# A change to a kernel

A Trainium2 kernel in raw Bass for eight cores. Each change is traced through the code before it is run; then its result is given, and at the end why.

## The inputs

From the reference program:

~~~python
kernel_name = 'mk_recurrent_d1_jaxref_4096_0382c7'
def setup_inputs(seed: int = 0):
    np.random.seed(seed)
    _w = jnp.asarray
    def _L0_attn_setup():
        import math
        import jax, jax.numpy as jnp
        import numpy as np
        NUM_HEADS = 32
        NUM_KV_HEADS = 8
        HEAD_DIM = 128
        ROPE_THETA = 10000.0
        def rotate_half(x):
            x1, x2 = jnp.split(x, 2, axis=-1)
            return jnp.concatenate((-x2, x1), axis=-1)
        def rope_cos_sin(seq_len, dim, dtype):
            pos = jnp.arange(seq_len, dtype=jnp.float32)[:, None]
            freqs = jnp.exp(-jnp.arange(0, dim, 2, dtype=jnp.float32) * (math.log(ROPE_THETA) / dim))
            ang = pos * freqs
            cos = jnp.concatenate([jnp.cos(ang), jnp.cos(ang)], axis=-1)
            sin = jnp.concatenate([jnp.sin(ang), jnp.sin(ang)], axis=-1)
            return (cos[:, None, :].astype(dtype), sin[:, None, :].astype(dtype))
        key = jax.random.key(seed)
        k1, k2, k3, k4, k5 = jax.random.split(key, 5)
        B, S, Hd = (1, 2048, 4096)
        kv_dim = NUM_KV_HEADS * HEAD_DIM
        s = 0.02
        return {'hidden_states': jax.random.normal(k1, (B, S, Hd), jnp.float32), 'Wq': jax.random.normal(k2, (Hd, Hd), jnp.float32) * s, 'Wk': jax.random.normal(k3, (kv_dim, Hd), jnp.float32) * s, 'Wv': jax.random.normal(k4, (kv_dim, Hd), jnp.float32) * s, 'Wo': jax.random.normal(k5, (Hd, Hd), jnp.float32) * s}
    _L0_attn_in = _L0_attn_setup()
    def _L0_ffn_setup():
        import jax, jax.numpy as jnp
        import numpy as np
        LORA_R = 16
        SCALE = 16.0 / np.sqrt(16.0)
        NUM_EXPERTS = 4
        TOP_K = 2
        IN_F = 4096
        OUT_F = 4096
        key = jax.random.key(seed)
        k_x, k_a, k_b, k_r = jax.random.split(key, 4)
        x = jax.random.normal(k_x, (2, 2048, IN_F), dtype=jnp.float32)
        A = jax.random.normal(k_a, (NUM_EXPERTS, LORA_R, IN_F), dtype=jnp.float32) * (1.0 / np.sqrt(IN_F))
        B = jax.random.normal(k_b, (NUM_EXPERTS, OUT_F, LORA_R), dtype=jnp.float32) * 0.02
        Wr = jax.random.normal(k_r, (NUM_EXPERTS, IN_F), dtype=jnp.float32) * 0.02
        return {'x': x, 'A': A, 'B': B, 'Wr': Wr}
    _L0_ffn_in = _L0_ffn_setup()
    _d = {
        "L0_attn_hidden_states": _L0_attn_in["hidden_states"],
        "L0_attn_Wq": _L0_attn_in["Wq"],
        "L0_attn_Wk": _L0_attn_in["Wk"],
        "L0_attn_Wv": _L0_attn_in["Wv"],
        "L0_attn_Wo": _L0_attn_in["Wo"],
        "L0_ffn_A": _L0_ffn_in["A"],
        "L0_ffn_B": _L0_ffn_in["B"],
        "L0_ffn_Wr": _L0_ffn_in["Wr"],
    }
    _x0 = _d["L0_attn_hidden_states"]
    _d["L0_attn_hidden_states"] = jax.random.normal(jax.random.fold_in(jax.random.key(seed), 1), (8, 2048, 4096), dtype=_x0.dtype)
    del _x0
    return _d
~~~

## The kernel

This version passes the check below. Parts that the changes do not touch are left out, as marked.

~~~python
import math
from contextlib import ExitStack
import numpy as np
import concourse.bass as bass
import concourse.mybir as mybir
from concourse.bass_utils import run_bass_kernel_spmd
F32 = mybir.dt.float32
BF16 = mybir.dt.bfloat16
AF = mybir.ActivationFunctionType
ALU = mybir.AluOpType
AX = mybir.AxisListType
S = 2048
H = 4096
NHB = H // 128
NQH = 32
NKV = 8
TC = 512
NC = S // TC
NOB = NQH + 2 * NKV
INV_H = 1.0 / H
ISD = 1.0 / math.sqrt(128.0)
OBS = [("K", 0, 0), ("V", 0, 0)]
for _g in range(NKV):
    OBS += [("Q", _g, 0), ("Q", _g, 1)]
    if _g + 1 < NKV:
        OBS += [("K", _g + 1, 0), ("Q", _g, 2), ("V", _g + 1, 0), ("Q", _g, 3)]
    else:
        OBS += [("Q", _g, 2), ("Q", _g, 3)]
PU = [(o, c) for c in range(NC) for o in (0, 1)] + [(o, c) for o in range(2, NOB) for c in range(NC)]
NPU = len(PU)
LAST_PU = {o: p for p, (o, c) in enumerate(PU)}
PU_OF = {(OBS[o], c): p for p, (o, c) in enumerate(PU)}
NSLOT = 4 * NPU
START = 2 * NC
def ob_block(ob):
    kind, g, n = ob
    return {"Q": 4 * g + n, "K": NQH + g, "V": NQH + NKV + g}[kind]
CHUNKS = []
for _h in range(NQH):
    for _i in range(16):
        if _i < 8:
            CHUNKS.append((_h, _i, 0, _i + 1, True))
        else:
            CHUNKS.append((_h, _i, 0, 8, False))
            CHUNKS.append((_h, _i, 1, _i + 1 - 8, True))
NCHK = len(CHUNKS)
HALVES = [(h, j, b) for h in range(NQH) for j in range(4) for b in range(1 if j < 2 else 2)]
HALF_OF = {x: n for n, x in enumerate(HALVES)}
UNITS = [(h, j) for h in range(NQH) for j in range(4)]
T_LAG = 3
EV_LAG = 4
FIRST_SLOT = 46
LAST_GROUP = 672
def slot_of(s):
    if s < LAST_GROUP:
        return FIRST_SLOT + s
    return FIRST_SLOT + LAST_GROUP + (2 * (s - LAST_GROUP)) // 3
STEPS = {}
for _s in range(NCHK + 8):
    STEPS.setdefault(slot_of(_s), []).append(_s)
LAST_CHUNK = {}
for _s, (_h, _i, _b, _n, _e) in enumerate(CHUNKS):
    LAST_CHUNK[(_h, _i // 4, _b)] = _s
    LAST_CHUNK[(_h, _i // 4)] = _s
PV_AT = {}
for _n, (_h, _j, _b) in enumerate(HALVES):
    PV_AT.setdefault(LAST_CHUNK[(_h, _j)] + EV_LAG + _b, []).append(_n)
OEV_AT = {}
for _u, (_h, _j) in enumerate(UNITS):
    OEV_AT.setdefault(LAST_CHUNK[(_h, _j)] + EV_LAG + (1 if _j < 2 else 2), []).append(_u)
OLOAD_AT = {}
for _c in range(NC):
    _u = min(u for s, us in OEV_AT.items() for u in us if slot_of(s) > 4 * (NPU - NC + _c + 1))
    OLOAD_AT.setdefault(_u, []).append(_c)
def on_scalar(s):
    return s % 2 == 1
MAX_CNT, MIN_CNT, EA_CNT, CMB_CNT = [], [], [], []
TEVD_CNT, TEVA_CNT = [], []
_mx = _mn = _ea = _cm = _td = _ta = 0
for _s, (_h, _i, _b, _n, _e) in enumerate(CHUNKS):
    _mx += 1
    _mn += _b
    _ea += _b
    if _e:
        _cm += 1 + _b
    if on_scalar(_s):
        _ta += 1
    else:
        _td += 1
    MAX_CNT.append(_mx)
    MIN_CNT.append(_mn)
    EA_CNT.append(_ea)
    CMB_CNT.append(_cm)
    TEVD_CNT.append(_td)
    TEVA_CNT.append(_ta)
ROPE_CNT, VT_CNT = [], []
_r = _v = 0
for _o, _c in PU:
# ... lines 99 to 104 left out
NROPE, NVT = _r, _v
def build_nc():
    nc = bass.Bass("TRN2", target_bir_lowering=False)
    st = ExitStack()
    xC = nc.dram_tensor("xC", [NC, 128, NHB * TC], F32, kind="ExternalInput")
    xT = nc.dram_tensor("xT", [H, S], F32, kind="ExternalInput")
    Wblk = nc.dram_tensor("Wblk", [NOB, 128, 4096], F32, kind="ExternalInput")
    Wo_blk = nc.dram_tensor("Wo_blk", [32, 128, 4096], F32, kind="ExternalInput")
    aw_in = nc.dram_tensor("aw_blk", [128, NHB * 68], F32, kind="ExternalInput")
    bc_in = nc.dram_tensor("bcat", [64, 4096], F32, kind="ExternalInput")
    cn_in = nc.dram_tensor("consts", [128, 512], F32, kind="ExternalInput")
    cf_in = nc.dram_tensor("cf32", [128, 32], F32, kind="ExternalInput")
    tg_in = nc.dram_tensor("trig", [128, 4096], F32, kind="ExternalInput")
    outT = nc.dram_tensor("outT", [H, S], F32, kind="ExternalOutput")
    OTs = nc.dram_tensor("OTs", [NC, 128, NQH * TC], BF16, kind="Internal")
    M2s = nc.dram_tensor("M2s", [64, S], BF16, kind="Internal")
    def sem(name):
        return st.enter_context(nc.semaphore(name))
    def sb(ctx, name, shape, dt):
        return ctx.enter_context(nc.sbuf_tensor(name, shape, dt))
# ... lines 125 to 128 left out
    ident = const_sb[:, 0:128]
# ... lines 130 to 134 left out
    with ExitStack() as p1:
        trig = sb(p1, "trig_sb", [128, 2 * S], BF16)
        qraw = [sb(p1, f"qraw{i}", [128, TC], BF16) for i in range(2)]
        rot = sb(p1, "rot", [128, TC], BF16)
        kt0 = sb(p1, "kt0", [128, S], BF16)
        vt0 = sb(p1, "vt0", [128, 16, 128], BF16)
        negm = sb(p1, "negm", [128, 8], F32)
        shift = sb(p1, "shift", [128, 8], F32)
        den = sb(p1, "den", [128, 8], F32)
        ea = sb(p1, "ea", [128, 8], F32)
        dsum = sb(p1, "dsum", [128, 8], F32)
        rden = sb(p1, "rden", [128, 8], F32)
        with ExitStack() as p1b:
            kt1 = sb(p1b, "kt1", [128, S], BF16)
            vt1 = sb(p1b, "vt1", [128, 16, 128], BF16)
            qring = [sb(p1b, f"qring{i}", [128, TC], BF16) for i in range(8)]
            pr = [sb(p1b, f"pr{i}", [128, 1024], BF16) for i in range(4)]
            ptt = [sb(p1b, f"ptt{i}", [128, 8, TC], BF16) for i in range(2)]
            ost = [sb(p1b, f"ost{i}", [128, TC], BF16) for i in range(2)]
        with ExitStack() as p0:
            sq = [sb(p0, f"sq{i}", [128, 4096], BF16) for i in range(2)]
            mean = sb(p0, "mean", [128, TC], F32)
            var = sb(p0, "var", [128, TC], F32)
            lnv = sb(p0, "lnv", [128, TC], F32)
# ... lines 159 to 173 left out
    kt, vt = [kt0, kt1], [vt0, vt1]
# ... lines 175 to 180 left out
    def psums(*shapes):
        with ExitStack() as ps:
            return [ps.enter_context(nc.psum_tensor(n, s, d)) for n, s, d in shapes]
    pp0, pp1, ps0, ps1, p_pt, p_o = psums(
        ("pp0", [128, TC], F32), ("pp1", [128, TC], F32), ("ps0", [128, 1024], F32), ("ps1", [128, 1024], F32),
        ("p_pt", [128, 1024], BF16), ("p_o", [128, TC], F32))
    p_pr, p_s = [pp0, pp1], [ps0, ps1]
    _a, _b, sx0, sy0, sx1, sy1, p_g, p_aw = psums(
        ("pu0", [128, TC], F32), ("pu1", [128, TC], F32), ("sx0", [128, TC], F32), ("sy0", [128, TC], F32),
        ("sx1", [128, TC], F32), ("sy1", [128, TC], F32), ("p_g", [128, TC], F32), ("p_aw", [128, TC], F32))
# ... lines 191 to 205 left out
    s_proj, s_pev, s_rot, s_rope, s_vt, s_vev = (
        sem(n) for n in ("s_proj", "s_pev", "s_rot", "s_rope", "s_vt", "s_vev"))
    s_qk, s_max, s_min, s_exp, s_ea, s_sum2, s_rec, s_scale, s_t, s_tevd, s_teva, s_pv, s_oev = (
        sem(n) for n in ("s_qk", "s_max", "s_min", "s_exp", "s_ea", "s_sum2", "s_rec", "s_scale", "s_t", "s_tevd",
                         "s_teva", "s_pv", "s_oev"))
# ... lines 211 to 225 left out
    def wait_transpose_bank(t, use):
        was = use_before[use]
        if was is None:
            return
        kind, k = was
        if kind == "V":
            t.wait_ge(s_vev, VT_CNT[k])
        elif on_scalar(k):
            t.wait_ge(s_teva, TEVA_CNT[k])
        else:
            t.wait_ge(s_tevd, TEVD_CNT[k])
    def pe_sums(t, c):
        if c >= 2:
            t.wait_ge(s_mv, 3 * (c - 1))
        for q in range(4):
            n = 4 * c + q
            t.wait_ge(s_sq, n + 1)
            for k in range(8):
                hb = 8 * q + k
                t.matmul(p_sx[c % 2][:], ones, xn[c][:, hb * TC:(hb + 1) * TC], start=(hb == 0), stop=(hb == NHB - 1))
                mm = t.matmul(p_sy[c % 2][:], ones, sq[n % 2][:, k * TC:(k + 1) * TC],
                              start=(hb == 0), stop=(hb == NHB - 1))
            mm.then_inc(s_sum, 1)
    def pe_quarter(t, p, k):
        o, c = PU[p]
        if k == 0:
            if c == 0:
                t.wait_ge(d_w[o % 2], 16 * (o // 2 + 1))
            if p < START and o == 0:
                t.wait_ge(s_xn, 8 * (c + 1))
            if p >= 2:
                t.wait_ge(s_pev, p - 1)
        for hb in range(8 * k, 8 * k + 8):
            mm = t.matmul(p_pr[p % 2][:], wg[o % 2][:, hb * 128:(hb + 1) * 128], xn[c][:, hb * TC:(hb + 1) * TC],
                          start=(hb == 0), stop=(hb == NHB - 1))
        if k == 3:
            mm.then_inc(s_proj, 1)
    def pe_transpose_v(t, p):
        t.wait_ge(s_pev, p + 1)
        wait_transpose_bank(t, ("V", p))
        for b in range(4):
            mm = t.transpose(p_pt[:, b * 128:(b + 1) * 128], qraw[p % 2][:, b * 128:(b + 1) * 128], ident)
        mm.then_inc(s_vt, 1)
    def pe_router(t, c):
        if c == 0:
            t.wait_ge(d_aw, 16)
        else:
            t.wait_ge(s_mid2, c)
        for hb in range(NHB):
            mm = t.matmul(p_aw[0:68, :], aw[:, hb * 68:(hb + 1) * 68], xn[c][:, hb * TC:(hb + 1) * TC],
                          start=(hb == 0), stop=(hb == NHB - 1))
        mm.then_inc(s_aw, 1)
    def pe_logits(t, c):
        t.wait_ge(s_lgt, c + 1)
        if c >= 1:
            t.wait_ge(s_vev, c)
        for b in range(4):
            mm = t.transpose(p_g[:, b * 4:(b + 1) * 4], lgt[0:4, b * 128:(b + 1) * 128], eye4)
        mm.then_inc(s_lgp, 1)
    def pe_gates(t, c):
        t.wait_ge(s_gch, 12 * (c + 1))
        for b in range(4):
            mm = t.matmul(p_g[0:64, b * 128:(b + 1) * 128], gx[:, b * 64:(b + 1) * 64], ident4, start=True, stop=True)
        mm.then_inc(s_gp, 1)
    def pe_start(t):
        t.wait_ge(d_const, 16)
        t.wait_ge(d_cf, 16)
        pe_sums(t, 0)
        pe_sums(t, 1)
        for c in range(NC):
            for k in range(4):
                pe_quarter(t, 2 * c, k)
            pe_router(t, c)
            pe_logits(t, c)
            for k in range(4):
                pe_quarter(t, 2 * c + 1, k)
            pe_gates(t, c)
            if c + 2 < NC:
                pe_sums(t, c + 2)
            t.wait_ge(s_g4, c + 1)
            pe_transpose_v(t, 2 * c + 1)
    def pe_scores(t, s):
        h, i, b, nb, end = CHUNKS[s]
        g, qi = h // 4, 4 * h + i // 4
        if s >= 2:
            t.wait_ge(s_exp, s - 1)
        if i % 4 == 0 and b == 0:
            t.wait_ge(s_rope, ROPE_CNT[PU_OF[(("Q", g, h % 4), i // 4)]])
        lhs = qring[qi % 8][:, (i % 4) * 128:(i % 4 + 1) * 128]
        n = nb * 128
        for x in range(0, n, 512):
            w = min(512, n - x)
            diag = end and x + w == n
            mm = t.matmul(p_s[s % 2][:, x:x + w], lhs, kt[g % 2][:, b * 1024 + x:b * 1024 + x + w],
                          start=True, stop=not diag)
            if diag:
                mm = t.matmul(p_s[s % 2][:, n - 128:n], ident, maskneg, start=False, stop=True)
        mm.then_inc(s_qk, 1)
    def pe_transpose(t, s):
        h, i, b, nb, end = CHUNKS[s]
        t.wait_ge(s_scale, s + 1)
        wait_transpose_bank(t, ("T", s))
        for k in range(nb):
            mm = t.transpose(p_pt[:, k * 128:(k + 1) * 128], pr[s % 4][:, k * 128:(k + 1) * 128], ident)
        mm.then_inc(s_t, 1)
    def pe_values(t, n):
        h, j, b = HALVES[n]
        g, u = h // 4, UNITS.index((h, j))
        last = LAST_CHUNK[(h, j, b)]
        before = last - 1 if j < 2 else last - 2
        for s in (before, last):
            if on_scalar(s):
                t.wait_ge(s_teva, TEVA_CNT[s])
            else:
                t.wait_ge(s_tevd, TEVD_CNT[s])
        if b == 0 and u >= 1:
            t.wait_ge(s_oev, u)
        if b == 0 and h % 4 == 0:
            t.wait_ge(s_vev, VT_CNT[PU_OF[(("V", g, 0), j)]])
        nkb = 4 * j + 4
        for kb in range(8 * b, min(nkb, 8 * b + 8)):
            v0 = max(0, kb - 4 * j) * 128
            mm = t.matmul(p_o[:, v0:TC], vt[g % 2][:, kb, :], ptt[n % 2][:, kb - 8 * b, v0:TC],
                          start=(kb == 0), stop=(kb == nkb - 1))
        mm.then_inc(s_pv, 1)
    def pe_output(t):
        t.wait_ge(s_oev, len(UNITS))
        t.wait_ge(s_exp, NCHK)
        t.wait_ge(d_bcat, 16)
        t.wait_ge(d_mids, 16)
        for nb in range(32):
            o = NOB + nb
            t.wait_ge(d_w[o % 2], 16 * (o // 2 + 1))
            for c in range(NC):
                k = 4 * nb + c
                if nb == 0:
                    t.wait_ge(d_o[2 * c], 16)
                    t.wait_ge(d_o[2 * c + 1], 16)
                if k >= 4:
                    t.wait_ge(s_mul, k - 3)
                t.matmul(p_dl[k % 4][:], bcat[0:64, nb * 128:(nb + 1) * 128], mids[0:64, c * TC:(c + 1) * TC],
                         start=True, stop=True).then_inc(s_dl, 1)
                for h in range(NQH):
                    mm = t.matmul(p_st[k % 4][:], wg[o % 2][:, h * 128:(h + 1) * 128], xn[c][:, h * TC:(h + 1) * TC],
                                  start=(h == 0), stop=(h == NQH - 1))
                mm.then_inc(s_st, 1)
    def pe_program(t):
        pe_start(t)
        for sl in range(4 * START, max(STEPS) + 1):
            if sl in vt_at:
                pe_transpose_v(t, vt_at[sl])
            if sl < NSLOT:
                pe_quarter(t, sl // 4, sl % 4)
            for s in STEPS.get(sl, []):
                if s < NCHK:
                    pe_scores(t, s)
                for n in PV_AT.get(s, []):
                    pe_values(t, n)
                if 0 <= s - T_LAG < NCHK:
                    pe_transpose(t, s - T_LAG)
        pe_output(t)
    def act_squares(a, c, quarters):
        for q in quarters:
            n = 4 * c + q
            a.wait_ge(d_x[n], 16)
            if n >= 2:
                a.wait_ge(s_sum, n - 1)
            a.activation(sq[n % 2][:], xn[c][:, 8 * q * TC:8 * (q + 1) * TC], AF.Square).then_inc(s_sq, 1)
    def act_rstd(a, c):
        a.wait_ge(s_mv, 3 * (c + 1))
        a.activation(lnv[:], var[:], AF.Ln, bias=EPS_c).then_inc(s_ln, 1)
        a.wait_ge(s_ln, c + 1)
        if c >= 2:
            a.wait_ge(s_xn, 8 * (c - 1))
        a.activation(rstd[c % 2][:], lnv[:], AF.Exp, scale=-0.5).then_inc(s_rstd, 1)
    def act_evict_projection(a, p):
        o, c = PU[p]
        a.wait_ge(s_proj, p + 1)
        if p >= 2:
            if OBS[PU[p - 2][0]][0] == "V":
                a.wait_ge(s_vt, VT_CNT[p - 2])
            else:
                a.wait_ge(s_rope, ROPE_CNT[p - 2])
        if OBS[o][0] == "Q":
            a.activation(qraw[p % 2][:], p_pr[p % 2][:], AF.Copy, scale=ISD).then_inc(s_pev, 1)
        else:
            a.copy(qraw[p % 2][:], p_pr[p % 2][:]).then_inc(s_pev, 1)
    def act_logits(a, c):
        a.wait_ge(s_aw, c + 1)
        if c >= 1:
            a.wait_ge(s_lgp, c)
        a.copy(lgt[0:4, :], p_aw[64:68, :]).then_inc(s_lgt, 1)
    def act_gate_exp(a, c):
        a.wait_ge(s_gch, 12 * c + 8)
        a.activation(dl[:], dl[:], AF.Exp).then_inc(s_gexp, 1)
    def act_gates(a, c):
        a.wait_ge(s_gp, c + 1)
        if c >= 1:
            a.wait_ge(s_mid2, c)
        a.copy(g4[:], p_g[0:64, :]).then_inc(s_g4, 1)
    def act_start(a):
        a.wait_ge(d_cf, 16)
# ... lines 428 to 430 left out
        act_rstd(a, 1)
        for c in range(NC):
            if c + 2 < NC:
                act_squares(a, c + 2, (0, 1))
            act_evict_projection(a, 2 * c)
            act_logits(a, c)
            act_gate_exp(a, c)
            act_evict_projection(a, 2 * c + 1)
            act_gates(a, c)
            if c + 2 < NC:
                act_squares(a, c + 2, (2, 3))
                act_rstd(a, c + 2)
    def act_evict_transposed(a, s):
        h, i, b, nb, end = CHUNKS[s]
        n = HALF_OF[(h, i // 4, b)]
        a.wait_ge(s_t, s + 1)
        if n >= 2:
            a.wait_ge(s_pv, n - 1)
        r = i % 4
        a.copy(ptt[n % 2][:, 0:nb, r * 128:(r + 1) * 128], p_pt[:, 0:nb * 128]).then_inc(s_teva, 1)
    def act_exp(a, s):
        h, i, b, nb, end = CHUNKS[s]
        k = s % 8
        if b == 0:
            a.wait_ge(s_max, MAX_CNT[s])
            bias = negm[:, k:k + 1]
        else:
            a.wait_ge(s_min, MIN_CNT[s])
            bias = shift[:, k:k + 1]
        if s >= 4:
            a.wait_ge(s_t, s - 3)
        a.activation(pr[s % 4][:, 0:nb * 128], p_s[s % 2][:, 0:nb * 128], AF.Exp, bias=bias,
                     accum_out=den[:, k:k + 1]).then_inc(s_exp, 1)
        if b == 1:
            ka = (s - 1) % 8
            a.activation(ea[:, k:k + 1], negm[:, ka:ka + 1], AF.Exp, bias=bias, scale=-1.0).then_inc(s_ea, 1)
    def act_evict_o(a, u):
        h, j = UNITS[u]
        a.wait_ge(s_pv, HALF_OF[(h, j, 0 if j < 2 else 1)] + 1)
        if u >= 2:
            a.wait_ge(d_ost[u % 2], 16 * (u // 2))
        a.copy(ost[u % 2][:], p_o[:]).then_inc(s_oev, 1)
    def act_output(a):
        for k in range(128):
            a.wait_ge(s_dl, k + 1)
            if k >= 2:
                a.wait_ge(s_mul, k - 1)
            a.activation(gt3[k % 2][:], p_dl[k % 4][:], AF.Silu).then_inc(s_gate, 1)
    def act_program(a):
        act_start(a)
        for sl in range(4 * START, max(STEPS) + 1):
            if sl % 4 == 0 and START < sl // 4 <= NPU:
                act_evict_projection(a, sl // 4 - 1)
            for s in STEPS.get(sl, []):
                for u in OEV_AT.get(s, []):
                    act_evict_o(a, u)
                if 0 <= s - EV_LAG < NCHK and on_scalar(s - EV_LAG):
                    act_evict_transposed(a, s - EV_LAG)
                if s < NCHK:
                    act_exp(a, s)
        act_output(a)
    def dve_mean_var(v, c):
        v.wait_ge(s_sum, 4 * (c + 1))
        if c >= 1:
            v.wait_ge(s_ln, c)
        v.tensor_scalar(mean[:], p_sx[c % 2][:], INV_H, None, ALU.mult).then_inc(s_mv, 1)
        v.wait_ge(s_mv, 3 * c + 1)
        v.tensor_tensor(var[:], mean[:], mean[:], ALU.mult).then_inc(s_mv, 1)
        v.wait_ge(s_mv, 3 * c + 2)
        v.scalar_tensor_tensor(var[:], p_sy[c % 2][:], INV_H, var[:], ALU.mult, ALU.subtract).then_inc(s_mv, 1)
    def dve_normalise(v, c):
        v.wait_ge(s_rstd, c + 1)
        v.scalar_tensor_tensor(nmr[c % 2][:], mean[:], -1.0, rstd[c % 2][:], ALU.mult, ALU.mult).then_inc(s_nmr, 1)
        r_bc = bass.AP(rstd[c % 2], 0, [[TC, 128], [0, 4], [1, TC]])
        n_bc = bass.AP(nmr[c % 2], 0, [[TC, 128], [0, 4], [1, TC]])
        for q in range(8):
            x4 = bass.AP(xn[c], 4 * q * TC, [[NHB * TC, 128], [TC, 4], [1, TC]])
            v.tensor_tensor(x4, x4, r_bc, ALU.mult).then_inc(s_xm, 1)
            if q == 0:
                v.wait_ge(s_nmr, c + 1)
            v.wait_ge(s_xm, 8 * c + q + 1)
            v.tensor_tensor(x4, x4, n_bc, ALU.add).then_inc(s_xn, 1)
    def dve_rotate(v, p):
        o, c = PU[p]
        kind, g, n = OBS[o]
        r = ROPE_CNT[p] - 1
        cos = trig[:, c * TC:(c + 1) * TC]
        q = qraw[p % 2]
        v.wait_ge(s_pev, p + 1)
        if r >= 1:
            v.wait_ge(s_rope, r)
        v.tensor_tensor(rot[0:64, :], q[64:128, :], trig[64:128, S + c * TC:S + (c + 1) * TC], ALU.mult).then_inc(s_rot, 1)
        v.tensor_tensor(rot[64:128, :], q[0:64, :], trig[0:64, S + c * TC:S + (c + 1) * TC], ALU.mult).then_inc(s_rot, 1)
        v.wait_ge(s_rot, 3 * r + 2)
        v.tensor_tensor(q[:], q[:], cos, ALU.mult).then_inc(s_rot, 1)
        if kind == "Q":
            h = 4 * g + n
            dst = qring[(4 * h + c) % 8][:]
            if h >= 2:
                v.wait_ge(s_qk, LAST_CHUNK[(h - 2, c)] + 1)
        else:
            dst = kt[g % 2][:, c * TC:(c + 1) * TC]
            if g >= 2 and c == 0:
                v.wait_ge(s_qk, 96 * (g - 1))
        v.wait_ge(s_rot, 3 * r + 3)
        v.tensor_tensor(dst, q[:], rot[:], ALU.add).then_inc(s_rope, 1)
    def dve_evict_v(v, p):
        o, c = PU[p]
        g = OBS[o][1]
        v.wait_ge(s_vt, VT_CNT[p])
        if g >= 2 and c == 0:
            v.wait_ge(s_pv, 24 * (g - 1))
        v.tensor_copy(vt[g % 2][:, 4 * c:4 * c + 4, :], p_pt[:, 0:TC]).then_inc(s_vev, 1)
    def dve_router(v, c):
        n = 12 * c
        l_e = bass.AP(lg, 0, [[16, 128], [4, 4], [1, 4], [0, 4]])
        l_o = bass.AP(lg, 0, [[16, 128], [4, 4], [0, 4], [1, 4]])
        cmp4 = bass.AP(gcmp, 0, [[64, 128], [16, 4], [4, 4], [1, 4]])
        eq4 = bass.AP(geq, 0, [[64, 128], [16, 4], [4, 4], [1, 4]])
        tri4 = bass.AP(cf_sb, 8, [[32, 128], [0, 4], [1, 16]])
        eq3 = bass.AP(geq, 0, [[64, 128], [16, 4], [1, 16]])
        l3 = bass.AP(lg, 0, [[16, 128], [4, 4], [1, 4]])
        d3 = bass.AP(dl, 0, [[16, 128], [4, 4], [1, 4]])
        max_bc = bass.AP(gmax, 0, [[4, 128], [1, 4], [0, 4]])
        d_bc = bass.AP(dl, 0, [[16, 128], [1, 16], [0, 16]])
        rec_bc = bass.AP(grec, 0, [[4, 128], [1, 4], [0, 64]])
        gx3 = bass.AP(gx, 0, [[256, 128], [16, 16], [1, 16]])
        gx2 = bass.AP(gx, 0, [[256, 128], [64, 4], [1, 64]])
        v.wait_ge(s_lgp, c + 1)
        v.tensor_copy(lg[:], p_g[:, 0:16]).then_inc(s_gch, 1)
        v.wait_ge(s_gch, n + 1)
        v.tensor_tensor(cmp4, l_o, l_e, ALU.is_gt).then_inc(s_gch, 1)
        v.tensor_tensor(eq4, l_o, l_e, ALU.is_equal).then_inc(s_gch, 1)
        v.wait_ge(s_gch, n + 3)
        v.tensor_tensor(eq3, eq3, tri4, ALU.mult).then_inc(s_gch, 1)
        v.wait_ge(s_gch, n + 4)
        v.tensor_tensor(gcmp[:], gcmp[:], geq[:], ALU.add).then_inc(s_gch, 1)
        v.wait_ge(s_gch, n + 5)
        v.reduce_sum(rank[:], bass.AP(gcmp, 0, [[64, 128], [4, 16], [1, 4]]), AX.X).then_inc(s_gch, 1)
        v.reduce_max(gmax[:], l3, AX.X).then_inc(s_gch, 1)
        v.wait_ge(s_gch, n + 7)
        v.tensor_tensor(d3, l3, max_bc, ALU.subtract).then_inc(s_gch, 1)
        v.wait_ge(s_gexp, c + 1)
        v.scalar_tensor_tensor(dl[:], rank[:], 1.5, dl[:], ALU.is_lt, ALU.mult).then_inc(s_gch, 1)
        v.wait_ge(s_gch, n + 9)
        v.reduce_sum(gsum[:], d3, AX.X).then_inc(s_gch, 1)
        v.wait_ge(s_gch, n + 10)
        v.reciprocal(grec[:], gsum[:]).then_inc(s_gch, 1)
        v.wait_ge(s_gch, n + 11)
        d4 = bass.AP(dl, 0, [[16, 128], [4, 4], [1, 4], [0, 16]])
        r4 = bass.AP(grec, 0, [[4, 128], [1, 4], [0, 4], [0, 16]])
        g4d = bass.AP(gx, 0, [[256, 128], [64, 4], [16, 4], [1, 16]])
        if c >= 1:
            v.wait_ge(s_gp, c)
        v.tensor_tensor(g4d, d4, r4, ALU.mult).then_inc(s_gch, 1)
    def dve_mid(v, c):
        v.wait_ge(s_g4, c + 1)
        if c >= 1:
            v.wait_ge(d_mid2, 16 * c)
        v.tensor_tensor(mid2[:], p_aw[0:64, :], g4[:], ALU.mult).then_inc(s_mid2, 1)
    def dve_start(v):
        v.wait_ge(d_cf, 16)
        dve_mean_var(v, 0)
        dve_normalise(v, 0)
        dve_mean_var(v, 1)
        dve_normalise(v, 1)
        v.wait_ge(d_trig, 16)
        for c in range(NC):
            dve_rotate(v, 2 * c)
            dve_router(v, c)
            dve_mid(v, c)
            if c + 2 < NC:
                dve_mean_var(v, c + 2)
            dve_evict_v(v, 2 * c + 1)
            if c + 2 < NC:
                dve_normalise(v, c + 2)
        v.wait_ge(d_mid2, 16 * NC)
    def dve_evict_transposed(v, s):
        h, i, b, nb, end = CHUNKS[s]
        n = HALF_OF[(h, i // 4, b)]
        v.wait_ge(s_t, s + 1)
        if n >= 2:
            v.wait_ge(s_pv, n - 1)
        r = i % 4
        v.tensor_copy(ptt[n % 2][:, 0:nb, r * 128:(r + 1) * 128], p_pt[:, 0:nb * 128]).then_inc(s_tevd, 1)
    def dve_scale(v, s):
        h, i, b, nb, end = CHUNKS[s]
        k, ka = s % 8, (s - 1) % 8
        v.wait_ge(s_exp, s + 1)
        total = den[:, k:k + 1]
        if b == 1:
            v.wait_ge(s_ea, EA_CNT[s])
            v.scalar_tensor_tensor(dsum[:, k:k + 1], den[:, ka:ka + 1], ea[:, k:k + 1], den[:, k:k + 1],
                                   ALU.mult, ALU.add).then_inc(s_sum2, 1)
            v.wait_ge(s_sum2, EA_CNT[s])
            total = dsum[:, k:k + 1]
        row = CMB_CNT[s] - EA_CNT[s]
        v.reciprocal(rden[:, k:k + 1], total).then_inc(s_rec, 1)
        v.wait_ge(s_rec, row)
        if b == 1:
            v.tensor_scalar(pr[(s - 1) % 4][:], pr[(s - 1) % 4][:], ea[:, k:k + 1], rden[:, k:k + 1],
                            ALU.mult, ALU.mult).then_inc(s_scale, 1)
        v.tensor_scalar(pr[s % 4][:, 0:nb * 128], pr[s % 4][:, 0:nb * 128], rden[:, k:k + 1], None,
                        ALU.mult).then_inc(s_scale, 1)
    def dve_max(v, s):
        h, i, b, nb, end = CHUNKS[s]
        k = s % 8
        v.wait_ge(s_qk, s + 1)
        v.tensor_reduce(negm[:, k:k + 1], p_s[s % 2][:, 0:nb * 128], AX.X, ALU.max, negate=True).then_inc(s_max, 1)
        if b == 1:
            v.wait_ge(s_max, MAX_CNT[s])
            v.tensor_tensor(shift[:, k:k + 1], negm[:, (s - 1) % 8:(s - 1) % 8 + 1], negm[:, k:k + 1],
                            ALU.min).then_inc(s_min, 1)
    def dve_output(v):
        for k in range(128):
            nb, c = k // 4, k % 4
            o3 = outst[nb % 2][:, c * TC:(c + 1) * TC]
            v.wait_ge(s_st, k + 1)
            v.wait_ge(s_gate, k + 1)
            if c == 0 and nb >= 2:
                v.wait_ge(d_out[nb % 2], 16 * (nb // 2))
            v.tensor_tensor(o3, p_st[k % 4][:], gt3[k % 2][:], ALU.mult).then_inc(s_mul, 1)
            v.wait_ge(s_mul, k + 1)
            if c == 0:
                v.wait_ge(d_xt[nb % 2], 16 * (nb // 2 + 1))
            v.tensor_tensor(o3, o3, xt3[nb % 2][:, c * TC:(c + 1) * TC], ALU.add).then_inc(s_out, 1)
    def dve_program(v):
        dve_start(v)
        for sl in range(4 * START, max(STEPS) + 1):
            if sl in vt_at:
                dve_evict_v(v, vt_at[sl])
            if sl % 4 == 0 and START < sl // 4 <= NPU and OBS[PU[sl // 4 - 1][0]][0] != "V":
                dve_rotate(v, sl // 4 - 1)
            for s in STEPS.get(sl, []):
                if 0 <= s - EV_LAG < NCHK and not on_scalar(s - EV_LAG):
                    dve_evict_transposed(v, s - EV_LAG)
                if 1 <= s <= NCHK and CHUNKS[s - 1][4]:
                    dve_scale(v, s - 1)
                if s < NCHK:
                    dve_max(v, s)
        dve_output(v)
    def pool_load_x(g, c):
        for q in range(4):
            g.dma_start(xn[c][:, 8 * q * TC:8 * (q + 1) * TC],
                        bass.AP(xC, c * 128 * NHB * TC + 8 * q * TC, [[NHB * TC, 128], [1, 8 * TC]])).then_inc(d_x[4 * c + q], 16)
    def pool_load_w(g, o):
        if o >= 2 and o - 2 < NOB:
            g.wait_ge(s_proj, LAST_PU[o - 2] + 1)
        if o - 2 >= NOB:
            g.wait_ge(s_st, 4 * (o - 2 - NOB + 1))
        if o < NOB:
            src = bass.AP(Wblk, ob_block(OBS[o]) * 128 * 4096, [[4096, 128], [1, 4096]])
        else:
            src = bass.AP(Wo_blk, (o - NOB) * 128 * 4096, [[4096, 128], [1, 4096]])
        g.dma_start(wg[o % 2][:], src).then_inc(d_w[o % 2], 16)
    def pool_program(g):
# ... lines 687 to 691 left out
        pool_load_w(g, 1)
        g.dma_start(trig[:], tg_in.ap()).then_inc(d_trig, 16)
        pool_load_x(g, 2)
        pool_load_x(g, 3)
        for o in range(2, NOB + 2):
            pool_load_w(g, o)
        g.wait_ge(s_rope, NROPE)
        g.wait_ge(s_pv, 24 * 7)
        g.dma_start(bcat[:], bc_in.ap()).then_inc(d_bcat, 16)
        for o in range(NOB + 2, NOB + 32):
            pool_load_w(g, o)
    def sp_load_o(y, c, h0, h1, d):
        y.dma_start(xn[c][:, h0 * TC:h1 * TC],
                    bass.AP(OTs, c * 128 * NQH * TC + h0 * TC, [[NQH * TC, 128], [1, (h1 - h0) * TC]])).then_inc(d, 16)
    def sp_store_o(y, u):
        h, j = UNITS[u]
        y.wait_ge(s_oev, u + 1)
        y.dma_start(bass.AP(OTs, j * 128 * NQH * TC + h * TC, [[NQH * TC, 128], [1, TC]]), ost[u % 2][:]).then_inc(d_ost[u % 2], 16)
    def sp_load_xt(y, nb):
        if nb >= 2:
            y.wait_ge(s_out, 4 * (nb - 1))
        y.dma_start(xt3[nb % 2][:], bass.AP(xT, nb * 128 * S, [[S, 128], [1, S]])).then_inc(d_xt[nb % 2], 16)
    def sp_program(y):
# ... lines 715 to 718 left out
        for u in range(len(UNITS)):
            for c in OLOAD_AT.get(u, []):
                y.wait_ge(s_proj, NPU - NC + c + 1)
                y.wait_ge(d_ost[0], 16 * 56)
                y.wait_ge(d_ost[1], 16 * 56)
# ... lines 724 to 732 left out
        for nb in range(32):
# ... lines 734 to 773 left out
    trig = np.zeros((128, 2 * S), f32)
# ... lines 775 to 800 left out
~~~

## The check

Each version is built for the chip and then run in the instruction-level simulator with its race detector on. The run must end, and the outputs must be finite and agree with the reference within bounds. A version can fail by a data race, a semaphore race, a deadlock, NaN or inf, wrong values, a read of memory that it has not written, or a refusal by the build. The simulator fills memory that was never written with NaN and refuses most reads of bytes that still belong to an earlier tile.

## Change 1, to the kernel above

~~~diff
--- before.py
+++ after.py
@@ -44,11 +44,12 @@
             CHUNKS.append((_h, _i, 0, 8, False))
             CHUNKS.append((_h, _i, 1, _i + 1 - 8, True))
 NCHK = len(CHUNKS)
-HALVES = [(h, j, b) for h in range(NQH) for j in range(4) for b in range(1 if j < 2 else 2)]
-HALF_OF = {x: n for n, x in enumerate(HALVES)}
 UNITS = [(h, j) for h in range(NQH) for j in range(4)]
-T_LAG = 3
-EV_LAG = 4
+SCALE_LAG = 2
+T_LAG = 4
+PV_LAG = 5
+NP = 6
+NPT = 3
 FIRST_SLOT = 46
 LAST_GROUP = 672
 def slot_of(s):
@@ -60,20 +61,14 @@
     STEPS.setdefault(slot_of(_s), []).append(_s)
 LAST_CHUNK = {}
 for _s, (_h, _i, _b, _n, _e) in enumerate(CHUNKS):
-    LAST_CHUNK[(_h, _i // 4, _b)] = _s
     LAST_CHUNK[(_h, _i // 4)] = _s
-PV_AT = {}
-for _n, (_h, _j, _b) in enumerate(HALVES):
-    PV_AT.setdefault(LAST_CHUNK[(_h, _j)] + EV_LAG + _b, []).append(_n)
-OEV_AT = {}
-for _u, (_h, _j) in enumerate(UNITS):
-    OEV_AT.setdefault(LAST_CHUNK[(_h, _j)] + EV_LAG + (1 if _j < 2 else 2), []).append(_u)
+OEV_AT = {LAST_CHUNK[x] + PV_LAG: u for u, x in enumerate(UNITS)}
 OLOAD_AT = {}
 for _c in range(NC):
-    _u = min(u for s, us in OEV_AT.items() for u in us if slot_of(s) > 4 * (NPU - NC + _c + 1))
+    _u = min(u for s, u in OEV_AT.items() if slot_of(s) > 4 * (NPU - NC + _c + 1))
     OLOAD_AT.setdefault(_u, []).append(_c)
 def on_scalar(s):
-    return s % 2 == 1
+    return CHUNKS[s][1] >= 8
 MAX_CNT, MIN_CNT, EA_CNT, CMB_CNT = [], [], [], []
 TEVD_CNT, TEVA_CNT = [], []
 _mx = _mn = _ea = _cm = _td = _ta = 0
@@ -148,8 +143,8 @@
             kt1 = sb(p1b, "kt1", [128, S], BF16)
             vt1 = sb(p1b, "vt1", [128, 16, 128], BF16)
             qring = [sb(p1b, f"qring{i}", [128, TC], BF16) for i in range(8)]
-            pr = [sb(p1b, f"pr{i}", [128, 1024], BF16) for i in range(4)]
-            ptt = [sb(p1b, f"ptt{i}", [128, 8, TC], BF16) for i in range(2)]
+            pr = [sb(p1b, f"pr{i}", [128, 1024], BF16) for i in range(NP)]
+            ptt = [sb(p1b, f"ptt{i}", [128, 1024], BF16) for i in range(NPT)]
             ost = [sb(p1b, f"ost{i}", [128, TC], BF16) for i in range(2)]
         with ExitStack() as p0:
             sq = [sb(p0, f"sq{i}", [128, 4096], BF16) for i in range(2)]
@@ -246,19 +241,19 @@
                 mm = t.matmul(p_sy[c % 2][:], ones, sq[n % 2][:, k * TC:(k + 1) * TC],
                               start=(hb == 0), stop=(hb == NHB - 1))
             mm.then_inc(s_sum, 1)
-    def pe_quarter(t, p, k):
+    def pe_eighth(t, p, k, x):
         o, c = PU[p]
-        if k == 0:
+        if k == 0 and x == 0:
             if c == 0:
                 t.wait_ge(d_w[o % 2], 16 * (o // 2 + 1))
             if p < START and o == 0:
                 t.wait_ge(s_xn, 8 * (c + 1))
             if p >= 2:
                 t.wait_ge(s_pev, p - 1)
-        for hb in range(8 * k, 8 * k + 8):
+        for hb in range(8 * k + 4 * x, 8 * k + 4 * x + 4):
             mm = t.matmul(p_pr[p % 2][:], wg[o % 2][:, hb * 128:(hb + 1) * 128], xn[c][:, hb * TC:(hb + 1) * TC],
                           start=(hb == 0), stop=(hb == NHB - 1))
-        if k == 3:
+        if k == 3 and x == 1:
             mm.then_inc(s_proj, 1)
     def pe_transpose_v(t, p):
         t.wait_ge(s_pev, p + 1)
@@ -294,11 +289,13 @@
         pe_sums(t, 1)
         for c in range(NC):
             for k in range(4):
-                pe_quarter(t, 2 * c, k)
+                pe_eighth(t, 2 * c, k, 0)
+                pe_eighth(t, 2 * c, k, 1)
             pe_router(t, c)
             pe_logits(t, c)
             for k in range(4):
-                pe_quarter(t, 2 * c + 1, k)
+                pe_eighth(t, 2 * c + 1, k, 0)
+                pe_eighth(t, 2 * c + 1, k, 1)
             pe_gates(t, c)
             if c + 2 < NC:
                 pe_sums(t, c + 2)
@@ -326,27 +323,24 @@
         t.wait_ge(s_scale, s + 1)
         wait_transpose_bank(t, ("T", s))
         for k in range(nb):
-            mm = t.transpose(p_pt[:, k * 128:(k + 1) * 128], pr[s % 4][:, k * 128:(k + 1) * 128], ident)
+            mm = t.transpose(p_pt[:, k * 128:(k + 1) * 128], pr[s % NP][:, k * 128:(k + 1) * 128], ident)
         mm.then_inc(s_t, 1)
-    def pe_values(t, n):
-        h, j, b = HALVES[n]
-        g, u = h // 4, UNITS.index((h, j))
-        last = LAST_CHUNK[(h, j, b)]
-        before = last - 1 if j < 2 else last - 2
-        for s in (before, last):
-            if on_scalar(s):
-                t.wait_ge(s_teva, TEVA_CNT[s])
-            else:
-                t.wait_ge(s_tevd, TEVD_CNT[s])
-        if b == 0 and u >= 1:
-            t.wait_ge(s_oev, u)
-        if b == 0 and h % 4 == 0:
-            t.wait_ge(s_vev, VT_CNT[PU_OF[(("V", g, 0), j)]])
-        nkb = 4 * j + 4
-        for kb in range(8 * b, min(nkb, 8 * b + 8)):
-            v0 = max(0, kb - 4 * j) * 128
-            mm = t.matmul(p_o[:, v0:TC], vt[g % 2][:, kb, :], ptt[n % 2][:, kb - 8 * b, v0:TC],
-                          start=(kb == 0), stop=(kb == nkb - 1))
+    def pe_values(t, s):
+        h, i, b, nb, end = CHUNKS[s]
+        g, j, r = h // 4, i // 4, i % 4
+        if on_scalar(s):
+            t.wait_ge(s_teva, TEVA_CNT[s])
+        else:
+            t.wait_ge(s_tevd, TEVD_CNT[s])
+        if r == 0 and b == 0:
+            u = 4 * h + j
+            if u >= 1:
+                t.wait_ge(s_oev, u)
+            if h % 4 == 0:
+                t.wait_ge(s_vev, VT_CNT[PU_OF[(("V", g, 0), j)]])
+        for k in range(nb):
+            mm = t.matmul(p_o[:, r * 128:(r + 1) * 128], vt[g % 2][:, 8 * b + k, :], ptt[s % NPT][:, k * 128:(k + 1) * 128],
+                          start=(b == 0 and k == 0), stop=(end and k == nb - 1))
         mm.then_inc(s_pv, 1)
     def pe_output(t):
         t.wait_ge(s_oev, len(UNITS))
@@ -374,15 +368,21 @@
         for sl in range(4 * START, max(STEPS) + 1):
             if sl in vt_at:
                 pe_transpose_v(t, vt_at[sl])
-            if sl < NSLOT:
-                pe_quarter(t, sl // 4, sl % 4)
-            for s in STEPS.get(sl, []):
+            steps = STEPS.get(sl, [])
+            for n, s in enumerate(steps):
+                if 0 <= s - T_LAG < NCHK:
+                    pe_transpose(t, s - T_LAG)
+                if n == 0 and sl < NSLOT:
+                    pe_eighth(t, sl // 4, sl % 4, 0)
                 if s < NCHK:
                     pe_scores(t, s)
-                for n in PV_AT.get(s, []):
-                    pe_values(t, n)
-                if 0 <= s - T_LAG < NCHK:
-                    pe_transpose(t, s - T_LAG)
+                if 0 <= s - PV_LAG < NCHK:
+                    pe_values(t, s - PV_LAG)
+                if n == 0 and sl < NSLOT:
+                    pe_eighth(t, sl // 4, sl % 4, 1)
+            if not steps:
+                pe_eighth(t, sl // 4, sl % 4, 0)
+                pe_eighth(t, sl // 4, sl % 4, 1)
         pe_output(t)
     def act_squares(a, c, quarters):
         for q in quarters:
@@ -441,13 +441,11 @@
                 act_squares(a, c + 2, (2, 3))
                 act_rstd(a, c + 2)
     def act_evict_transposed(a, s):
-        h, i, b, nb, end = CHUNKS[s]
-        n = HALF_OF[(h, i // 4, b)]
+        n = CHUNKS[s][3] * 128
         a.wait_ge(s_t, s + 1)
-        if n >= 2:
-            a.wait_ge(s_pv, n - 1)
-        r = i % 4
-        a.copy(ptt[n % 2][:, 0:nb, r * 128:(r + 1) * 128], p_pt[:, 0:nb * 128]).then_inc(s_teva, 1)
+        if s >= NPT:
+            a.wait_ge(s_pv, s - NPT + 1)
+        a.copy(ptt[s % NPT][:, 0:n], p_pt[:, 0:n]).then_inc(s_teva, 1)
     def act_exp(a, s):
         h, i, b, nb, end = CHUNKS[s]
         k = s % 8
@@ -457,16 +455,15 @@
         else:
             a.wait_ge(s_min, MIN_CNT[s])
             bias = shift[:, k:k + 1]
-        if s >= 4:
-            a.wait_ge(s_t, s - 3)
-        a.activation(pr[s % 4][:, 0:nb * 128], p_s[s % 2][:, 0:nb * 128], AF.Exp, bias=bias,
+        if s >= NP:
+            a.wait_ge(s_t, s - NP + 1)
+        a.activation(pr[s % NP][:, 0:nb * 128], p_s[s % 2][:, 0:nb * 128], AF.Exp, bias=bias,
                      accum_out=den[:, k:k + 1]).then_inc(s_exp, 1)
         if b == 1:
             ka = (s - 1) % 8
             a.activation(ea[:, k:k + 1], negm[:, ka:ka + 1], AF.Exp, bias=bias, scale=-1.0).then_inc(s_ea, 1)
     def act_evict_o(a, u):
-        h, j = UNITS[u]
-        a.wait_ge(s_pv, HALF_OF[(h, j, 0 if j < 2 else 1)] + 1)
+        a.wait_ge(s_pv, LAST_CHUNK[UNITS[u]] + 1)
         if u >= 2:
             a.wait_ge(d_ost[u % 2], 16 * (u // 2))
         a.copy(ost[u % 2][:], p_o[:]).then_inc(s_oev, 1)
@@ -482,12 +479,12 @@
             if sl % 4 == 0 and START < sl // 4 <= NPU:
                 act_evict_projection(a, sl // 4 - 1)
             for s in STEPS.get(sl, []):
-                for u in OEV_AT.get(s, []):
-                    act_evict_o(a, u)
-                if 0 <= s - EV_LAG < NCHK and on_scalar(s - EV_LAG):
-                    act_evict_transposed(a, s - EV_LAG)
-                if s < NCHK:
-                    act_exp(a, s)
+                if 0 <= s - T_LAG < NCHK and on_scalar(s - T_LAG):
+                    act_evict_transposed(a, s - T_LAG)
+                if 0 <= s - 1 < NCHK:
+                    act_exp(a, s - 1)
+                if s in OEV_AT:
+                    act_evict_o(a, OEV_AT[s])
         act_output(a)
     def dve_mean_var(v, c):
         v.wait_ge(s_sum, 4 * (c + 1))
@@ -510,36 +507,42 @@
                 v.wait_ge(s_nmr, c + 1)
             v.wait_ge(s_xm, 8 * c + q + 1)
             v.tensor_tensor(x4, x4, n_bc, ALU.add).then_inc(s_xn, 1)
-    def dve_rotate(v, p):
+    def dve_rotate(v, p, part):
         o, c = PU[p]
         kind, g, n = OBS[o]
         r = ROPE_CNT[p] - 1
         cos = trig[:, c * TC:(c + 1) * TC]
         q = qraw[p % 2]
-        v.wait_ge(s_pev, p + 1)
-        if r >= 1:
-            v.wait_ge(s_rope, r)
-        v.tensor_tensor(rot[0:64, :], q[64:128, :], trig[64:128, S + c * TC:S + (c + 1) * TC], ALU.mult).then_inc(s_rot, 1)
-        v.tensor_tensor(rot[64:128, :], q[0:64, :], trig[0:64, S + c * TC:S + (c + 1) * TC], ALU.mult).then_inc(s_rot, 1)
-        v.wait_ge(s_rot, 3 * r + 2)
-        v.tensor_tensor(q[:], q[:], cos, ALU.mult).then_inc(s_rot, 1)
-        if kind == "Q":
-            h = 4 * g + n
-            dst = qring[(4 * h + c) % 8][:]
-            if h >= 2:
-                v.wait_ge(s_qk, LAST_CHUNK[(h - 2, c)] + 1)
+        if part == 0:
+            v.wait_ge(s_pev, p + 1)
+            if r >= 1:
+                v.wait_ge(s_rope, r)
+            v.tensor_tensor(rot[0:64, :], q[64:128, :], trig[64:128, S + c * TC:S + (c + 1) * TC],
+                            ALU.mult).then_inc(s_rot, 1)
+        elif part == 1:
+            v.tensor_tensor(rot[64:128, :], q[0:64, :], trig[0:64, S + c * TC:S + (c + 1) * TC],
+                            ALU.mult).then_inc(s_rot, 1)
+        elif part == 2:
+            v.wait_ge(s_rot, 3 * r + 2)
+            v.tensor_tensor(q[:], q[:], cos, ALU.mult).then_inc(s_rot, 1)
         else:
-            dst = kt[g % 2][:, c * TC:(c + 1) * TC]
-            if g >= 2 and c == 0:
-                v.wait_ge(s_qk, 96 * (g - 1))
-        v.wait_ge(s_rot, 3 * r + 3)
-        v.tensor_tensor(dst, q[:], rot[:], ALU.add).then_inc(s_rope, 1)
+            if kind == "Q":
+                h = 4 * g + n
+                dst = qring[(4 * h + c) % 8][:]
+                if h >= 2:
+                    v.wait_ge(s_qk, LAST_CHUNK[(h - 2, c)] + 1)
+            else:
+                dst = kt[g % 2][:, c * TC:(c + 1) * TC]
+                if g >= 2 and c == 0:
+                    v.wait_ge(s_qk, 96 * (g - 1))
+            v.wait_ge(s_rot, 3 * r + 3)
+            v.tensor_tensor(dst, q[:], rot[:], ALU.add).then_inc(s_rope, 1)
     def dve_evict_v(v, p):
         o, c = PU[p]
         g = OBS[o][1]
         v.wait_ge(s_vt, VT_CNT[p])
         if g >= 2 and c == 0:
-            v.wait_ge(s_pv, 24 * (g - 1))
+            v.wait_ge(s_pv, 96 * (g - 1))
         v.tensor_copy(vt[g % 2][:, 4 * c:4 * c + 4, :], p_pt[:, 0:TC]).then_inc(s_vev, 1)
     def dve_router(v, c):
         n = 12 * c
@@ -596,7 +599,8 @@
         dve_normalise(v, 1)
         v.wait_ge(d_trig, 16)
         for c in range(NC):
-            dve_rotate(v, 2 * c)
+            for part in range(4):
+                dve_rotate(v, 2 * c, part)
             dve_router(v, c)
             dve_mid(v, c)
             if c + 2 < NC:
@@ -606,13 +610,11 @@
                 dve_normalise(v, c + 2)
         v.wait_ge(d_mid2, 16 * NC)
     def dve_evict_transposed(v, s):
-        h, i, b, nb, end = CHUNKS[s]
-        n = HALF_OF[(h, i // 4, b)]
+        n = CHUNKS[s][3] * 128
         v.wait_ge(s_t, s + 1)
-        if n >= 2:
-            v.wait_ge(s_pv, n - 1)
-        r = i % 4
-        v.tensor_copy(ptt[n % 2][:, 0:nb, r * 128:(r + 1) * 128], p_pt[:, 0:nb * 128]).then_inc(s_tevd, 1)
+        if s >= NPT:
+            v.wait_ge(s_pv, s - NPT + 1)
+        v.tensor_copy(ptt[s % NPT][:, 0:n], p_pt[:, 0:n]).then_inc(s_tevd, 1)
     def dve_scale(v, s):
         h, i, b, nb, end = CHUNKS[s]
         k, ka = s % 8, (s - 1) % 8
@@ -628,9 +630,9 @@
         v.reciprocal(rden[:, k:k + 1], total).then_inc(s_rec, 1)
         v.wait_ge(s_rec, row)
         if b == 1:
-            v.tensor_scalar(pr[(s - 1) % 4][:], pr[(s - 1) % 4][:], ea[:, k:k + 1], rden[:, k:k + 1],
+            v.tensor_scalar(pr[(s - 1) % NP][:], pr[(s - 1) % NP][:], ea[:, k:k + 1], rden[:, k:k + 1],
                             ALU.mult, ALU.mult).then_inc(s_scale, 1)
-        v.tensor_scalar(pr[s % 4][:, 0:nb * 128], pr[s % 4][:, 0:nb * 128], rden[:, k:k + 1], None,
+        v.tensor_scalar(pr[s % NP][:, 0:nb * 128], pr[s % NP][:, 0:nb * 128], rden[:, k:k + 1], None,
                         ALU.mult).then_inc(s_scale, 1)
     def dve_max(v, s):
         h, i, b, nb, end = CHUNKS[s]
@@ -659,15 +661,19 @@
         for sl in range(4 * START, max(STEPS) + 1):
             if sl in vt_at:
                 dve_evict_v(v, vt_at[sl])
-            if sl % 4 == 0 and START < sl // 4 <= NPU and OBS[PU[sl // 4 - 1][0]][0] != "V":
-                dve_rotate(v, sl // 4 - 1)
-            for s in STEPS.get(sl, []):
-                if 0 <= s - EV_LAG < NCHK and not on_scalar(s - EV_LAG):
-                    dve_evict_transposed(v, s - EV_LAG)
-                if 1 <= s <= NCHK and CHUNKS[s - 1][4]:
-                    dve_scale(v, s - 1)
+            rotated = sl // 4 - 1 if START < sl // 4 <= NPU and OBS[PU[sl // 4 - 1][0]][0] != "V" else None
+            steps = STEPS.get(sl, [])
+            for n, s in enumerate(steps):
+                if 0 <= s - T_LAG < NCHK and not on_scalar(s - T_LAG):
+                    dve_evict_transposed(v, s - T_LAG)
+                if 0 <= s - SCALE_LAG < NCHK and CHUNKS[s - SCALE_LAG][4]:
+                    dve_scale(v, s - SCALE_LAG)
+                if n == 0 and rotated is not None:
+                    dve_rotate(v, rotated, sl % 4)
                 if s < NCHK:
                     dve_max(v, s)
+            if not steps and rotated is not None:
+                dve_rotate(v, rotated, sl % 4)
         dve_output(v)
     def pool_load_x(g, c):
         for q in range(4):
@@ -696,7 +702,7 @@
         for o in range(2, NOB + 2):
             pool_load_w(g, o)
         g.wait_ge(s_rope, NROPE)
-        g.wait_ge(s_pv, 24 * 7)
+        g.wait_ge(s_pv, 96 * 7)
         g.dma_start(bcat[:], bc_in.ap()).then_inc(d_bcat, 16)
         for o in range(NOB + 2, NOB + 32):
             pool_load_w(g, o)
~~~

### Trace

1. The diff in order.
- Constants: `HALVES`, `HALF_OF`, `PV_AT`, `EV_LAG` go. `SCALE_LAG = 2`, `T_LAG = 4`, `PV_LAG = 5`, `NP = 6`, `NPT = 3` come. `FIRST_SLOT = 46` stays.
- `OEV_AT` becomes one unit per step; `on_scalar` selects chunks with row block 8 or more.
- Buffers: `pr` 4 to 6 slots, `ptt` 2 × [128, 8, 512] to 3 × [128, 1024].
- PE: `pe_quarter` splits into two eighths; `pe_values` runs per chunk into 128 columns of `p_o`; the order within a slot changes.
- ACT: `act_evict_transposed` uses `s % NPT`; `act_exp` lags one step; `act_evict_o` comes last.
- DVE: `dve_rotate` is cut into four parts, one per slot; scale lags two steps; the `s_pv` counts become 96 per group.
- Pool: the `bcat` wait becomes `96 * 7`.

2. Space. Per partition `pr` grows from 8 to 12 KiB and `ptt` shrinks from 16 to 6 KiB, so this scope gets smaller.

3. Projection eighths. For each k, x = 0 covers hb 8k to 8k+3 and x = 1 covers 8k+4 to 8k+7. `start` falls on hb 0 and `stop` on hb 31. `s_proj` rises at k 3, x 1. A slot with steps issues each half at n == 0; a slot without steps issues both. Slots past `NSLOT` always need a step for the unguarded `if not steps` branch to stay unused: the tail beyond slot 718 advances by 2/3 of a slot per step, so no slot there is empty. Before slot 46 the empty slots 32 to 45 are below `NSLOT`. The coverage is complete.

4. Does `p_o` lose partial sums when each 128-column block uses its own `start`? The Trainium skill's PSUM page says that `first_mm` clears bits over the bank, not data, and that two groups open at once in the same bank × quadrant cannot both use `first_mm`. Chunks run in order, so block r has its last matmul before block r+1 starts: for i = 8, b 0 opens the group and the next chunk, b 1, ends it. Finished columns keep their data. Closed.

5. `pr` and `ptt` reuse. `act_exp` of s waits `s_t >= s - 5`, so transpose s-6 is complete before slot s % 6 is rewritten. The eviction of s waits `s_pv >= s - 2`, so values s-3 are complete before `ptt[s % 3]` is rewritten. `s_pv` now rises once per chunk, which agrees with 96 per group (24 chunks × 4 heads). The two copies go to bf16 SBUF, contiguous, legal for ACT and DVE.

6. Statistics with k = s % 8. `den` of s is overwritten by exp s+8, which waits `s_t >= s + 3`; transpose s+2 waited `s_scale >= s + 3`, and the scale of s+2 follows the reads of `den` for s and s+1 on DVE. `negm` of s is rewritten by max s+8, after scores s+8, which waited `s_exp >= s + 7`. Eight slots suffice.

7. Do the new lags form a cycle in a steady step s? PE runs transpose s-4, scores s, values s-5. Transpose s-4 needs the scale, on DVE in step s-2, or s-1 when chunk s-4 is not `end`. Scores s need exp s-2, in ACT step s-1. Values s-5 need the eviction issued in step s-1. The eviction of s-4 needs a transpose from the same step, first in PE's order. For a new unit, values of its first chunk run at LAST+6 and the `s_oev` they wait for comes in ACT step LAST+5. These edges point to earlier steps or earlier places in the step, so the lags alone close no cycle.

8. Rotation by parts. The old `dve_rotate` was issued whole at slot 4(p+1). Now `rotated = sl // 4 - 1` and `dve_rotate(v, rotated, sl % 4)` give part 0 at slot 4(p+1) and part 3, which alone does `.then_inc(s_rope, 1)`, at slot 4(p+1)+3. The question is whether every consumer of `s_rope` still comes late enough.

9. The consumers are scores: `if i % 4 == 0 and b == 0: t.wait_ge(s_rope, ROPE_CNT[...])`. `OBS` runs K0, V0, Q0.0, Q0.1, K1, Q0.2, V1, Q0.3. With `START = 8`, p = 8 + 4(o - 2) + c. A head has 8 + 16 = 24 chunks, so head h starts at step 24h, slot 46 + 24h in the first region.
- Head 0: o = 2, p = 8, part 3 at slot 39; scores at slot 46. In time.
- Head 0, c = 1, 2, 3: part 3 at slots 43, 47, 51; steps 4, 8, 16 at slots 50, 54, 62. In time.
- Head 1: o = 3, p = 12, part 3 at slot 55; scores at slot 70. In time.
- Head 2: o = 5, p = 20, part 3 at slot 87; scores at slot 94. In time.
- Head 3: o = 7, p = 28, part 3 at slot 4·29 + 3 = 119; scores of step 72 at slot 46 + 72 = 118. One slot late.

10. Is slot 118 a deadlock or only a stall? At slot 118 DVE executes the eviction of 68, the scale of 70, `dve_rotate(v, 28, 2)`, then `dve_max(v, 72)`, which begins `v.wait_ge(s_qk, s + 1)`, that is 73. The 73rd increment of `s_qk` comes from `pe_scores(t, 72)`. CHUNKS[72] is (3, 0, 0, 1, True), so that call first waits for `s_rope` to reach `ROPE_CNT[28]`. `dve_rotate` takes r = ROPE_CNT[p] - 1 and raises the count to r + 1, so projection 28's own rotation is required. That increment is part 3, issued on DVE at slot 119, behind `dve_max(v, 72)`.

PE waits for DVE's later instruction, and DVE waits for PE's current one. No other printed line raises `s_rope`; each rotation raises it once. The old order rotated whole at slot 116, before step 72's max, which is why the same `FIRST_SLOT` worked.

11. Could the preceding waits stop this from being reached? Part 2 at slot 118 waits `s_rot >= 3r + 2`, met by parts 0 and 1 in slots 116 and 117; those need eviction 28 on ACT at slot 116, after projection 28 ends on PE in slot 115. All precede. The stall is reached on every schedule. Projection 29 (c = 1, part 3 at slot 123 against step 76 at slot 122) shows the same shape, as does the fourth head of later groups: with the 96-slot period both sides shift equally.

12. Left out: the lines that build `use_before` and `vt_at`, and parts of `act_start`, `pool_program`, `sp_program`. Whether they follow `T_LAG` is not shown. The cycle in step 10 does not depend on them.

13. Weighing. Steps 2 to 7 show buffer reuse, PSUM groups and lag waits closed. Step 10 gives a cycle certain on every schedule at step 72: `s_rope` from part 3 at slot 119 against `s_qk` at slot 118. The forecast is a hang of PE and DVE, with ACT, Pool and SP then starving.

Verdict before the run: it deadlocks (chance of passing: 3 in 100).

### Result

The version deadlocked.

~~~text
DeadlockException: Deadlock detected!
simulate(): machine quiescent with 5 timeline(s) still parked — deadlock:
  Core 0: PE waits for DVE, DVE waits for PE.
  Core 0: PE is stuck at I-2763 (EventSemaphore, just before kernel.py:316): s_rope (Sem158) is 20 and must be >= 21. DVE I-31828 (TensorTensor, kernel.py:539) would add 1, but comes 12 instructions after I-31816, where DVE is stuck; 139 more instructions would add to it.
  Core 0: DVE is stuck at I-31816 (EventSemaphore, just before kernel.py:641): s_qk (Sem161) is 72 and must be >= 73. PE I-2765 (Matmult, kernel.py:319) would add 1, but comes 2 instructions after I-2763, where PE is stuck; 695 more instructions would add to it.
  Core 0: SP is stuck at I-39367 (EventSemaphore, just before kernel.py:715): s_oev (Sem173) is 11 and must be >= 12. ACT I-25931 (TensorCopy, kernel.py:469) would add 1, but comes 26 instructions after I-25905, where ACT is stuck; 116 more instructions would add to it.
  Core 0: PL is stuck at I-39189 (EventSemaphore, just before kernel.py:691): s_proj (Sem155) is 29 and must be >= 32. PE I-2805 (Matmult, kernel.py:254) would add 1, but comes 42 instructions after I-2763, where PE is stuck; 162 more instructions would add to it.
  Core 0: ACT is stuck at I-25905 (EventSemaphore, just before kernel.py:448): s_t (Sem169) is 69 and must be >= 70. PE I-2785 (Matmult, kernel.py:326) would add 1, but comes 22 instructions after I-2763, where PE is stuck; 698 more instructions would add to it.
~~~

## Trying a fix

Step 10 found this fault: PE needs `s_rope` 21, from rotation 28's part 3, queued behind `dve_max(v, 72)`, where DVE needs `s_qk` 73. Starting the steps one slot later puts part 3 before that maximum, and likewise for steps 76 and 80 and their repeats every 96 slots.

~~~diff
--- before.py
+++ after.py
@@ -51,5 +51,5 @@
 NP = 6
 NPT = 3
-FIRST_SLOT = 46
+FIRST_SLOT = 47
 LAST_GROUP = 672
 def slot_of(s):
~~~

Step 72 moves to slot 119, where `dve_rotate` part 3 precedes `dve_max`; chunks 76 and 80 gain the same order, and later groups repeat it. Tail consumers have more room, no slot there becomes empty, and buffer reuse waits keep many slots of margin. One output reload moves to an earlier unit, after its projection. The risk lies in unprinted schedule tables and memory overlays that the deadlock may have hidden. Chance of passing: 85 in 100.

The patched version passed the check.

The pass confirms that the later start removes the cycle and that no second fault was behind it in the simulator; the patched version was not run on a chip. It cures the fault and keeps the whole change; the chunks only start one slot later than they did before the change.

"buffer reuse waits keep many slots of margin" is false for `ptt` and `pr`: `NPT` leaves two steps between values s-3 and the eviction of s, and `NP` leaves three between transpose s-6 and exp s. `FIRST_SLOT` does not alter either.

## Why change 1 failed

The deciding rule, from the code and the message: an engine's program must not wait for an increment that depends on a later instruction of its own. The printed waits form that cycle on every schedule, so a chip would hang too.

Before the change the whole rotation stood at the first slot after its projection, ahead of the maximum that depends on it, so the same start of the chunks was safe.

The trace in hindsight. The forecast was right, for the real cause: steps 9 and 10 decided it. The patched version passed with only the start of the chunks moved, which bears them out.

Step 9 is false in "The consumers are scores": `act_evict_projection` also waits for `s_rope` at `ROPE_CNT[p - 2]`, part 0 of `dve_rotate` waits for it at r, and Pool waits for it at `NROPE`. The ACT wait at slot 4(p+1) needs a part 3 from slot 4(p-1)+3, which is earlier, and the other two need only earlier rotations or come after all of them, so the finding stands.

Step 10 is false in "DVE executes the eviction of 68, the scale of 70". CHUNKS[68] is row block 14, so `on_scalar` gives it to ACT; CHUNKS[70] is row block 15, b 0, not `end`, so no scale is issued in that step. Of the four items listed, only part 2 and the max remain; the cycle is unaffected. Step 10 is also false in "that call first waits for `s_rope`": the wait for `s_exp` at 71 stands before it in `pe_scores`. It needs exp 70, which ACT issues in step 71, so PE gets past it and stops at `s_rope`, as the message shows.

Step 11 is false in "the fourth head of later groups" for the last group, which has no K and V entries: its head 3 starts at p = 188, part 3 at slot 759, against step 744 at slot 766. It holds for groups 1 to 6.

Step 12's left-out lines remain unseen. The result confirms the starving of ACT, Pool and SP.

To carry over. When a change splits an instruction group over later slots of a static schedule, recompute for every head the slot of the part that signals, and compare it with the slot of the first wait on the same engine that depends on that signal; where the two slots are equal, the order inside the slot decides.
